# A change to a kernel

A Trainium2 kernel in raw Bass. Each change is traced through the code before it is run; then its result is given, and at the end why.

## The inputs

From the reference program:

~~~python
kernel_name = 'mk_xattn_seq_d1_seqx_r4_5ea32c'
_drawn_inputs = setup_inputs
def setup_inputs(seed: int=0):
    np.random.seed(seed)
    _w = jnp.asarray
    def _rec_inputs():
        import jax
        import jax.numpy as jnp
        _rk = jax.random.key(seed)
        x = -0.000125 + 0.9999 * jax.random.normal(jax.random.fold_in(_rk, 1), (32, 128, 1024), jnp.float32)
        _lenS = 128 - jax.random.randint(jax.random.fold_in(_rk, 7), (32,), 0, max(1, 128 // 4) + 1, jnp.int32)
        _lenS2 = 128 - jax.random.randint(jax.random.fold_in(_rk, 8), (32,), 0, max(1, 128 // 4) + 1, jnp.int32)
        _ctx_4096P = jax.random.normal(jax.random.fold_in(_rk, 11), (32, 16, 1024), jnp.float32)
        _ctx_4096c = jax.random.dirichlet(jax.random.fold_in(_rk, 511), 0.3 * jnp.ones((16,), jnp.float32), (32, 128))
        _ctx_4096t = jnp.einsum('bsk,bkd->bsd', _ctx_4096c, _ctx_4096P)
        _ctx_4096t = _ctx_4096t * jax.lax.rsqrt(jnp.mean(jnp.square(_ctx_4096t)) + 1e-12) * 0.953939
        ctx_4096 = -1.52775e-05 + 0.999936 * (_ctx_4096t + 0.3 * jax.random.normal(jax.random.fold_in(_rk, 611), (32, 128, 1024), jnp.float32))
        return (x, ctx_4096)
    x, ctx_4096 = _rec_inputs()
    def _L0_xattn_setup():
        import jax, jax.numpy as jnp
        import numpy as np
        NUM_HEADS = 8
        EPS = 1e-05
        def _conv1x1(W, b, t):
            return jnp.einsum('oc,bcl->bol', W, t) + b[None, :, None]
        key = jax.random.key(seed)
        ks = jax.random.split(key, 12)
        B, C, E, L = (16, 128, 128, 1024)
        s = lambda k, shape, sc=1.0: jax.random.normal(k, shape, dtype=jnp.float32) * sc
        return {'x': s(ks[0], (B, E, L)), 'y': s(ks[1], (B, C, L)), 'Wq': s(ks[2], (E, C), 0.02), 'bq': jnp.zeros((E,), jnp.float32), 'Wk': s(ks[3], (E, C), 0.02), 'bk': jnp.zeros((E,), jnp.float32), 'Wv': s(ks[4], (E, E), 0.02), 'bv': jnp.zeros((E,), jnp.float32), 'Wo': s(ks[5], (E, E), 0.02), 'bo': jnp.zeros((E,), jnp.float32), 'gn_w': jnp.ones((E,), jnp.float32), 'gn_b': jnp.zeros((E,), jnp.float32)}
    _L0_xattn_all = _L0_xattn_setup()
    _L0_xattn_in = {k: v for k, v in _L0_xattn_all.items() if k in ('Wq', 'bq', 'Wk', 'bk', 'Wv', 'bv', 'Wo', 'bo', 'gn_w', 'gn_b')}
    del _L0_xattn_all
    return {'x': x, 'ctx_4096': ctx_4096, 'L0_xattn_Wq': _L0_xattn_in['Wq'], 'L0_xattn_bq': _L0_xattn_in['bq'], 'L0_xattn_Wk': _L0_xattn_in['Wk'], 'L0_xattn_bk': _L0_xattn_in['bk'], 'L0_xattn_Wv': _L0_xattn_in['Wv'], 'L0_xattn_bv': _L0_xattn_in['bv'], 'L0_xattn_Wo': _L0_xattn_in['Wo'], 'L0_xattn_bo': _L0_xattn_in['bo'], 'L0_xattn_gn_w': _L0_xattn_in['gn_w'], 'L0_xattn_gn_b': _L0_xattn_in['gn_b']}
def setup_inputs(seed=0):
    import zlib
    import numpy as np
    out = dict(_drawn_inputs(seed))
    spreads = {'L0_xattn_bq': (0.0, 0.575),
     'L0_xattn_bk': (0.0, 0.575),
     'L0_xattn_bv': (0.0, 0.678),
     'L0_xattn_bo': (0.0, 0.1),
     'L0_xattn_gn_w': (1.0, 0.2),
     'L0_xattn_gn_b': (0.0, 0.1)}
    factors = {'ctx_4096': 4.089, 'L0_xattn_Wq': 2.903, 'L0_xattn_Wk': 2.724}
    for name, (base, spread) in spreads.items():
        noise = np.random.default_rng([zlib.crc32(name.encode()), seed]).standard_normal(out[name].shape)
        drawn = base * np.exp(spread * noise) if base else spread * noise
        out[name] = jnp.asarray(drawn.astype(out[name].dtype))
    for name, factor in factors.items():
        out[name] = (out[name] * factor).astype(out[name].dtype)
    return out
~~~

## The kernel

This version passes the check below.

~~~python
from contextlib import ExitStack
import concourse.bass as bass
from concourse import mybir
ALU = mybir.AluOpType
ACT = mybir.ActivationFunctionType
F32 = mybir.dt.float32
F32R = mybir.dt.float32r
HEADS = 8
EPS = 1e-5
OFF_HEAD = 1e30
SLOTS = 4
LAGS = 5
EARLY = 2
WARM_UP = 8
FILL = 1
def xattn_groupnorm_kernel(nc, x, yT, weights, biases, columns, out):
    B, E, L = x.shape
    C = yT.shape[2]
    P = 128
    assert E == P and C == P and L % (4 * P) == 0 and B % SLOTS == 0
    DH = E // HEADS
    CH = L // P
    HALF = L // 2
    HCH = CH // 2
    HL = 2 * C + 2
    SCALE = float(E) ** -0.5
    with ExitStack() as ctx:
        def sb(name, shape, dt=F32):
            return ctx.enter_context(nc.sbuf_tensor(name, shape, dt))
        def ps(name, shape, dt=F32):
            return ctx.enter_context(nc.psum_tensor(name, shape, dt))
        def sem(name):
            return ctx.enter_context(nc.semaphore(name))
        y_sb = sb("y_sb", [P, SLOTS, CH, C])
        x_sb = sb("x_sb", [P, SLOTS, L])
        out_sb = sb("out_sb", [P, SLOTS, L])
        hl_sb = sb("hl_sb", [P, SLOTS, CH, HL], F32R)
        lsuma = sb("lsuma", [P, CH // 4, C])
        lsumb = sb("lsumb", [P, CH // 4, C])
        lsum2 = sb("lsum2", [P, CH // 4, C])
        lsum = sb("lsum", [P, 2, C], F32R)
        b2_sb = sb("b2_sb", [P, 2, C], F32R)
        g_sb = sb("g_sb", [P, 2, C])
        s_sb = sb("s_sb", [P, 2])
        p_sb = sb("p_sb", [P, 2, E])
        sbk_sb = sb("sbk_sb", [P, 2, E])
        sc_sb = sb("sc_sb", [P, 2, E])
        a_sb = sb("a_sb", [P, 2, E])
        r_sb = sb("r_sb", [P, 2, E])
        m_sb = sb("m_sb", [P, 2, E + 1])
        smin = sb("smin", [P, 2])
        zsum = sb("zsum", [P, 2])
        zinv = sb("zinv", [P, 2])
        bn = sb("bn", [P, 2, 2, 6])
        mv = sb("mv", [P, 2, 2])
        colsum = sb("colsum", [P, 2])
        st_in = sb("st_in", [P, 2, 3])
        cp = sb("cp", [P, 2])
        nvar = sb("nvar", [P, 2])
        veps = sb("veps", [P, 2])
        rstd = sb("rstd", [P, 2])
        wshift = sb("wshift", [P, 2])
        gain = sb("gain", [P, 3])
        shift = sb("shift", [P, 3])
        w_in = sb("w_in", [P, 4, P])
        wkT, woT, wv = w_in[:, 1, :], w_in[:, 2, :], w_in[:, 3, :]
        wqT = sb("wqT", [P, P])
        ident = sb("ident", [P, P + 1])
        ident_r = sb("ident_r", [P, P], F32R)
        onesn = sb("onesn", [P, P])
        ones_r = sb("ones_r", [P, 2], F32R)
        mask = sb("mask", [P, HEADS, DH])
        diag = sb("diag", [P, 2, E])
        bqB = sb("bqB", [P, E])
        bkB = sb("bkB", [P, E])
        bq_col = sb("bq_col", [P, 1])
        k0 = sb("k0", [P, E])
        cols = sb("cols", [P, 6])
        bq_raw, bk_raw, bv, bo, gn_w, gn_b = cols[:, 0:1], cols[:, 1:2], cols[:, 2:3], cols[:, 3:4], cols[:, 4:5], cols[:, 5:6]
        nhalf = sb("nhalf", [P, 1])
        warm = sb("warm", [P, 1])
        g_ps = ps("g_ps", [P, 512])
        ps_ps = ps("ps_ps", [P, 4, P])
        rm_ps = ps("rm_ps", [P, 512])
        st_ps = ps("st_ps", [P, 512])
        o_ps = ps("o_ps", [P, 2, L])
        row_ps = rm_ps[:, 0:2 * E].rearrange("p (v e) -> p v e", v=2)
        p_ps, sc_ps, r_ps, m_ps = ps_ps[:, 0, :], ps_ps[:, 1, :], rm_ps[:, 0:P], rm_ps[:, 256:256 + E + 1]
        s_ps = g_ps[:, 2 * C:2 * C + 1]
        early_ps = st_ps[:, 4:4 + 2 * EARLY]
        o_last = [g_ps[:, :], ps_ps[:, :, :].rearrange("p a b -> p (a b)")]
        y_in = [sem(f"y_in{k}") for k in range(SLOTS)]
        x_in = [sem(f"x_in{k}") for k in range(SLOTS)]
        out_done = [sem(f"out_done{k}") for k in range(SLOTS)]
        w_loaded = sem("w_loaded")
        c_loaded = sem("c_loaded")
        const_pool = sem("const_pool")
        const_dve = sem("const_dve")
        rows_ready = sem("rows_ready")
        bq_copied = sem("bq_copied")
        bk_copied = sem("bk_copied")
        wq_scaled = sem("wq_scaled")
        k0_ready = sem("k0_ready")
        h_ready = sem("h_ready")
        l_ready = sem("l_ready")
        lsuma_ready = sem("lsuma_ready")
        lsumb_ready = sem("lsumb_ready")
        lsum2_ready = sem("lsum2_ready")
        lsum_ready = sem("lsum_ready")
        hl_ready = sem("hl_ready")
        b2_copied = sem("b2_copied")
        g_ready = sem("g_ready")
        g_copied = sem("g_copied")
        s_copied = sem("s_copied")
        p_ready = sem("p_ready")
        p_copied = sem("p_copied")
        sbk_ready = sem("sbk_ready")
        sc_ready = sem("sc_ready")
        smin_ready = sem("smin_ready")
        exp_done = sem("exp_done")
        zinv_ready = sem("zinv_ready")
        a_ready = sem("a_ready")
        r_ready = sem("r_ready")
        r_copied = sem("r_copied")
        m_ready = sem("m_ready")
        m_copied = sem("m_copied")
        o_ready = sem("o_ready")
        bn_done = sem("bn_done")
        mv_ready = sem("mv_ready")
        pivot_ready = sem("pivot_ready")
        dev_ready = sem("dev_ready")
        q_ready = sem("q_ready")
        st_ready = sem("st_ready")
        nvar_ready = sem("nvar_ready")
        veps_ready = sem("veps_ready")
        rstd_ready = sem("rstd_ready")
        wshift_ready = sem("wshift_ready")
        affine_ready = sem("affine_ready")
        affine_dve = sem("affine_dve")
        normed = sem("normed")
        normed_dve = sem("normed_dve")
        LAST = B - 1
        def live(b):
            return 0 <= b < B
        def loads(b):
            return 16 * (b // SLOTS + 1)
        def batch(dram, b):
            return dram[bass.ds(b, 1)].rearrange("a p l -> p (a l)")
        def half_of(half):
            return slice(half * HALF, (half + 1) * HALF)
        def o_half(b, half):
            return o_last[half] if b == LAST else o_ps[:, b % 2, half_of(half)]
        block = ctx.enter_context(nc.Block())
        @block.sync
        def _(sp):
            def load_y(b):
                if not live(b):
                    return
                if b >= SLOTS:
                    sp.wait_ge(l_ready, 2 * (b - SLOTS + 1))
                sp.dma_start(y_sb[:, b % SLOTS, :, :].rearrange("p j c -> p (j c)"),
                             yT[bass.ds(b, 1)].rearrange("a (p j) c -> p (a j c)", p=P)).then_inc(y_in[b % SLOTS], 16)
            def load_x(b):
                if not live(b):
                    return
                if b >= SLOTS:
                    sp.wait_ge(o_ready, 2 * (b - SLOTS + 1))
                sp.dma_start(x_sb[:, b % SLOTS, :], batch(x, b)).then_inc(x_in[b % SLOTS], 16)
            def store(b):
                if not live(b):
                    return
                if b == LAST:
                    sp.wait_ge(normed_dve, 1)
                    sp.dma_start(batch(out, b)[:, half_of(1)], out_sb[:, b % SLOTS, half_of(1)]).then_inc(out_done[b % SLOTS], 16)
                    return
                sp.wait_ge(normed, b + 1)
                sp.dma_start(batch(out, b), out_sb[:, b % SLOTS, :]).then_inc(out_done[b % SLOTS], 16)
            for b in range(SLOTS):
                load_y(b)
            for t in range(B + LAGS):
                if t >= 1:
                    load_y(t + SLOTS - 1)
                load_x(t)
                store(t - 5)
            for k in range(SLOTS):
                sp.wait_ge(out_done[k], 16 * (B // SLOTS + (k == LAST % SLOTS)))
        @block.gpsimd
        def _(pool):
            nc.gpsimd.memset(nhalf[:, :], -0.5).then_inc(const_pool, 1)
            nc.gpsimd.memset(ident[:, 0:P], 0.0).then_inc(const_pool, 1)
            nc.gpsimd.memset(mask[:, :, :], 0.0).then_inc(const_pool, 1)
            pool.wait_ge(const_pool, 3)
            nc.gpsimd.affine_select(out=ident[:, 0:P], in_=ident[:, 0:P], compare_op=ALU.not_equal, fill=1.0,
                                    base=0, pattern=[[-1, P]], channel_multiplier=1).then_inc(const_pool, 1)
            nc.gpsimd.affine_select(out=mask[:, :, :], in_=mask[:, :, :], compare_op=ALU.is_ge, fill=OFF_HEAD,
                                    base=0, pattern=[[-DH, HEADS], [0, DH]], channel_multiplier=1).then_inc(const_pool, 1)
            pool.wait_ge(const_pool, 5)
            nc.gpsimd.affine_select(out=mask[:, :, :], in_=mask[:, :, :], compare_op=ALU.is_ge, fill=OFF_HEAD,
                                    base=DH - 1, pattern=[[DH, HEADS], [0, DH]], channel_multiplier=-1).then_inc(const_pool, 1)
            def low(b, half):
                return hl_sb[:, b % SLOTS, half * HCH:(half + 1) * HCH, C:2 * C].bitcast(F32)
            def fold_first(b):
                if not EARLY <= b < B:
                    return
                n = b - EARLY
                pool.wait_ge(l_ready, 2 * b + 1)
                if n >= 1:
                    pool.wait_ge(lsum2_ready, n)
                part = low(b, 0)
                nc.gpsimd.tensor_tensor(lsuma[:, :, :], part[:, 0:HCH // 2, :], part[:, HCH // 2:HCH, :],
                                        ALU.add).then_inc(lsuma_ready, 1)
            def fold_second(b):
                if not EARLY <= b < B:
                    return
                n = b - EARLY
                pool.wait_ge(l_ready, 2 * b + 2)
                if n >= 1:
                    pool.wait_ge(lsum2_ready, n)
                part = low(b, 1)
                nc.gpsimd.tensor_tensor(lsumb[:, :, :], part[:, 0:HCH // 2, :], part[:, HCH // 2:HCH, :],
                                        ALU.add).then_inc(lsumb_ready, 1)
            def fold_sum(b):
                if not EARLY <= b < B:
                    return
                n = b - EARLY
                pool.wait_ge(lsuma_ready, n + 1)
                pool.wait_ge(lsumb_ready, n + 1)
                if n >= 1:
                    pool.wait_ge(lsum_ready, n)
                nc.gpsimd.tensor_tensor(lsum2[:, :, :], lsuma[:, :, :], lsumb[:, :, :], ALU.add).then_inc(lsum2_ready, 1)
            def fold_last(b):
                if not EARLY <= b < B:
                    return
                n = b - EARLY
                pool.wait_ge(lsum2_ready, n + 1)
                if n >= 2:
                    pool.wait_ge(g_ready, b - 1)
                nc.gpsimd.tensor_tensor(lsum[:, b % 2, :], lsum2[:, 0, :], lsum2[:, 1, :], ALU.add).then_inc(lsum_ready, 1)
            def inverse_deviation(b):
                if not live(b):
                    return
                pool.wait_ge(veps_ready, b + 1)
                if b >= 2:
                    pool.wait_ge(affine_ready, b - 1)
                nc.gpsimd.tensor_tensor(rstd[:, b % 2:b % 2 + 1], veps[:, b % 2:b % 2 + 1], nhalf[:, :], ALU.pow).then_inc(rstd_ready, 1)
            for t in range(B + LAGS):
                inverse_deviation(t - 5)
                fold_second(t - 1)
                fold_sum(t - 1)
                fold_last(t - 1)
                fold_first(t)
        @block.scalar
        def _(act):
            act.wait_ge(const_pool, 1)
            nc.scalar.activation(warm[:, :], nhalf[:, :], ACT.Exp)
            act.dma_start(cols[:, :], columns).then_inc(c_loaded, 16)
            act.dma_start(w_in[:, :, :].rearrange("p w c -> p (w c)"), weights).then_inc(w_loaded, 16)
            def round_half(b, half):
                if not live(b):
                    return
                if half == 0:
                    act.wait_ge(y_in[b % SLOTS], loads(b))
                    if b >= SLOTS:
                        act.wait_ge(g_ready, b - SLOTS + 1)
                chunks = slice(half * HCH, (half + 1) * HCH)
                nc.scalar.copy(hl_sb[:, b % SLOTS, chunks, 0:C], y_sb[:, b % SLOTS, chunks, :]).then_inc(h_ready, 1)
            def bias_rows():
                act.wait_ge(rows_ready, 1)
                nc.scalar.copy(bqB[:, :], row_ps[:, 0, :]).then_inc(bq_copied, 1)
                nc.scalar.copy(bkB[:, :], row_ps[:, 1, :]).then_inc(bk_copied, 1)
            def copy_cross(b):
                if not live(b):
                    return
                act.wait_ge(hl_ready, b + 1)
                if b >= 2:
                    act.wait_ge(g_copied, b - 1)
                nc.scalar.copy(b2_sb[:, b % 2, :], g_ps[:, C:2 * C]).then_inc(b2_copied, 1)
            def scale_bk(b):
                if not live(b):
                    return
                if b == 0:
                    act.wait_ge(bk_copied, 1)
                act.wait_ge(s_copied, b + 1)
                if b >= 2:
                    act.wait_ge(sc_ready, b - 1)
                nc.scalar.mul(sbk_sb[:, b % 2, :], bkB[:, :], s_sb[:, b % 2:b % 2 + 1]).then_inc(sbk_ready, 1)
            def exponential(b):
                if not live(b):
                    return
                act.wait_ge(smin_ready, b + 1)
                if b >= 2:
                    act.wait_ge(r_ready, b - 1)
                nc.scalar.activation(a_sb[:, b % 2, :], sc_sb[:, b % 2, :], ACT.Exp, bias=smin[:, b % 2:b % 2 + 1], scale=-1.0,
                                     accum_out=zsum[:, b % 2:b % 2 + 1]).then_inc(exp_done, 1)
            def normalise(b):
                if not live(b):
                    return
                act.wait_ge(zinv_ready, b + 1)
                nc.scalar.mul(a_sb[:, b % 2, :], a_sb[:, b % 2, :], zinv[:, b % 2:b % 2 + 1]).then_inc(a_ready, 1)
            def copy_r(b):
                if not live(b):
                    return
                act.wait_ge(r_ready, b + 1)
                if b >= 2:
                    act.wait_ge(m_ready, b - 1)
                nc.scalar.copy(r_sb[:, b % 2, :], r_ps).then_inc(r_copied, 1)
            def gain_and_shift(b):
                if not 0 <= b < LAST:
                    return
                if b == 0:
                    act.wait_ge(c_loaded, 16)
                act.wait_ge(rstd_ready, b + 1)
                nc.scalar.mul(gain[:, b % 2:b % 2 + 1], gn_w, rstd[:, b % 2:b % 2 + 1])
                act.wait_ge(wshift_ready, b + 1)
                nc.scalar.activation(shift[:, b % 2:b % 2 + 1], wshift[:, b % 2:b % 2 + 1], ACT.Identity,
                                     bias=gn_b, scale=rstd[:, b % 2:b % 2 + 1]).then_inc(affine_ready, 1)
            def output(b):
                if not live(b):
                    return
                if b >= SLOTS:
                    act.wait_ge(out_done[b % SLOTS], loads(b - SLOTS))
                if b == LAST:
                    act.wait_ge(affine_dve, 1)
                    nc.scalar.activation(out_sb[:, b % SLOTS, half_of(0)], o_half(b, 0), ACT.Identity,
                                         bias=shift[:, 2:3], scale=gain[:, 2:3]).then_inc(normed, 1)
                    act.wait_ge(normed, B)
                    act.dma_start(batch(out, b)[:, half_of(0)], out_sb[:, b % SLOTS, half_of(0)]).then_inc(out_done[b % SLOTS], 16)
                    return
                act.wait_ge(affine_ready, b + 1)
                nc.scalar.activation(out_sb[:, b % SLOTS, :], o_ps[:, b % 2, :], ACT.Identity,
                                     bias=shift[:, b % 2:b % 2 + 1], scale=gain[:, b % 2:b % 2 + 1]).then_inc(normed, 1)
            for t in range(B + LAGS):
                exponential(t - 3)
                normalise(t - 3)
                gain_and_shift(t - 5)
                scale_bk(t - 2)
                copy_r(t - 3)
                round_half(t, 0)
                output(t - 5)
                if t == 0:
                    round_half(0, 1)
                    bias_rows()
                if t == 1:
                    round_half(1, 1)
                copy_cross(t - 1)
                if t > 1:
                    round_half(t, 1)
        @block.vector
        def _(dve):
            nc.vector.memset(onesn[:, :], -1.0 / E).then_inc(const_dve, 1)
            nc.vector.memset(ones_r[:, :].bitcast(F32), 1.0).then_inc(const_dve, 1)
            nc.vector.memset(hl_sb[:, :, :, 2 * C:HL].bitcast(F32), 1.0).then_inc(const_dve, 1)
            dve.wait_ge(const_pool, 6)
            nc.vector.tensor_copy(ident_r[:, :], ident[:, 0:P]).then_inc(const_dve, 1)
            dve.wait_ge(c_loaded, 16)
            nc.vector.tensor_scalar(diag[:, 0, :], ident[:, 0:P], bq_raw, SCALE * E, ALU.mult, ALU.mult).then_inc(const_dve, 1)
            nc.vector.tensor_scalar(diag[:, 1, :], ident[:, 0:P], bk_raw, -float(E), ALU.mult, ALU.mult).then_inc(const_dve, 1)
            nc.vector.tensor_scalar(bq_col[:, :], bq_raw, -SCALE * L, None, ALU.mult).then_inc(const_dve, 1)
            def rest_half(b, half):
                if not live(b):
                    return
                chunks = slice(half * HCH, (half + 1) * HCH)
                dve.wait_ge(h_ready, 2 * b + 1 + half)
                nc.vector.tensor_tensor(hl_sb[:, b % SLOTS, chunks, C:2 * C], y_sb[:, b % SLOTS, chunks, :],
                                        hl_sb[:, b % SLOTS, chunks, 0:C].bitcast(F32), ALU.subtract).then_inc(l_ready, 1)
            def scale_wq():
                dve.wait_ge(w_loaded, 16)
                nc.vector.tensor_scalar(wqT[:, :], w_in[:, 0, :], -SCALE, None, ALU.mult).then_inc(wq_scaled, 1)
            def mask_and_bias():
                dve.wait_ge(bk_copied, 1)
                dve.wait_ge(const_dve, 7)
                nc.vector.scalar_tensor_tensor(out=k0[:, :], in0=bkB[:, :], scalar=bq_col[:, :],
                                               in1=mask[:, :, :].rearrange("p h d -> p (h d)"),
                                               op0=ALU.mult, op1=ALU.add).then_inc(k0_ready, 1)
            def add_gram(b):
                if not live(b):
                    return
                dve.wait_ge(g_ready, b + 1)
                if b >= 2:
                    dve.wait_ge(p_ready, b - 1)
                nc.vector.tensor_tensor(g_sb[:, b % 2, :], g_ps[:, 0:C], b2_sb[:, b % 2, :].bitcast(F32), ALU.add).then_inc(g_copied, 1)
            def copy_sum(b):
                if not live(b):
                    return
                dve.wait_ge(g_ready, b + 1)
                if b >= 2:
                    dve.wait_ge(sbk_ready, b - 1)
                if b < EARLY:
                    nc.vector.tensor_scalar(s_sb[:, b % 2:b % 2 + 1], s_ps, early_ps[:, 2 * b:2 * b + 1], None, ALU.add).then_inc(s_copied, 1)
                else:
                    nc.vector.tensor_copy(s_sb[:, b % 2:b % 2 + 1], s_ps).then_inc(s_copied, 1)
            def add_query_bias(b):
                if not live(b):
                    return
                if b == 0:
                    dve.wait_ge(bq_copied, 1)
                dve.wait_ge(s_copied, b + 1)
                dve.wait_ge(p_ready, b + 1)
                if b >= 2:
                    dve.wait_ge(sc_ready, b - 1)
                nc.vector.scalar_tensor_tensor(out=p_sb[:, b % 2, :], in0=bqB[:, :], scalar=s_sb[:, b % 2:b % 2 + 1],
                                               in1=p_ps, op0=ALU.mult, op1=ALU.add).then_inc(p_copied, 1)
            def minimum(b):
                if not live(b):
                    return
                if b == 0:
                    dve.wait_ge(k0_ready, 1)
                if b >= 2:
                    dve.wait_ge(exp_done, b - 1)
                dve.wait_ge(sc_ready, b + 1)
                nc.vector.tensor_tensor_reduce(out=sc_sb[:, b % 2, :], in0=sc_ps, in1=k0[:, :], scale=1.0,
                                               scalar=3e38, op0=ALU.add, op1=ALU.min,
                                               accum_out=smin[:, b % 2:b % 2 + 1]).then_inc(smin_ready, 1)
            def invert_sum(b):
                if not live(b):
                    return
                dve.wait_ge(exp_done, b + 1)
                nc.vector.reciprocal(zinv[:, b % 2:b % 2 + 1], zsum[:, b % 2:b % 2 + 1]).then_inc(zinv_ready, 1)
            def fold_matrix(b):
                if not live(b):
                    return
                dve.wait_ge(m_ready, b + 1)
                nc.vector.tensor_tensor_reduce(out=m_sb[:, b % 2, 0:E], in0=m_ps[:, 0:E], in1=ident[:, 0:P], scale=1.0,
                                               scalar=0.0, op0=ALU.add, op1=ALU.add, accum_out=colsum[:, b % 2:b % 2 + 1])
                nc.vector.tensor_tensor(m_sb[:, b % 2, E:E + 1], m_ps[:, E:E + 1], bo, ALU.add).then_inc(m_copied, 1)
            def pivot_column(b):
                if not live(b):
                    return
                dve.wait_ge(x_in[b % SLOTS], loads(b))
                dve.wait_ge(m_copied, b + 1)
                nc.vector.scalar_tensor_tensor(out=st_in[:, (b + 1) % 2, 2:3], in0=colsum[:, b % 2:b % 2 + 1],
                                               scalar=x_sb[:, b % SLOTS, 0:1], in1=m_sb[:, b % 2, E:E + 1],
                                               op0=ALU.mult, op1=ALU.add).then_inc(pivot_ready, 1)
            def statistics_of(b, half):
                if not live(b):
                    return
                dve.wait_ge(o_ready, 2 * b + 1 + half)
                nc.vector.bn_stats(bn[:, b % 2, half, :], o_half(b, half)).then_inc(bn_done, 1)
            def aggregate(b):
                if not live(b):
                    return
                dve.wait_ge(bn_done, 2 * b + 2)
                nc.vector.bn_aggr(mv[:, b % 2, :], bn[:, b % 2, :, :].rearrange("p a b -> p (a b)")).then_inc(mv_ready, 1)
            def deviation(b):
                if not live(b):
                    return
                dve.wait_ge(mv_ready, b + 1)
                nc.vector.tensor_tensor(st_in[:, b % 2, 0:1], mv[:, b % 2, 0:1], cp[:, b % 2:b % 2 + 1], ALU.add).then_inc(dev_ready, 1)
            def square(b):
                if not live(b):
                    return
                dve.wait_ge(dev_ready, b + 1)
                nc.vector.tensor_scalar(st_in[:, b % 2, 1:2], st_in[:, b % 2, 0:1], st_in[:, b % 2, 0:1], mv[:, b % 2, 1:2],
                                        ALU.mult, ALU.add).then_inc(q_ready, 1)
            def negative_variance(b):
                if not live(b):
                    return
                dve.wait_ge(st_ready, b + 2)
                nc.vector.tensor_scalar(nvar[:, b % 2:b % 2 + 1], st_ps[:, 0:1], st_ps[:, 0:1], st_ps[:, 1:2],
                                        ALU.mult, ALU.add).then_inc(nvar_ready, 1)
            def shift_by_pivot(b):
                if not live(b):
                    return
                dve.wait_ge(st_ready, b + 1)
                nc.vector.tensor_tensor(cp[:, b % 2:b % 2 + 1], m_sb[:, b % 2, E:E + 1], st_ps[:, 2:3], ALU.add)
            def weighted_shift(b):
                if not live(b):
                    return
                if b >= 2:
                    dve.wait_ge(affine_ready, b - 1)
                dve.wait_ge(st_ready, b + 2)
                nc.vector.scalar_tensor_tensor(out=wshift[:, b % 2:b % 2 + 1], in0=st_ps[:, 0:1], scalar=cp[:, b % 2:b % 2 + 1],
                                               in1=gn_w, op0=ALU.add, op1=ALU.mult).then_inc(wshift_ready, 1)
            def variance(b):
                if not live(b):
                    return
                dve.wait_ge(nvar_ready, b + 1)
                nc.vector.tensor_scalar(veps[:, b % 2:b % 2 + 1], nvar[:, b % 2:b % 2 + 1], -1.0, EPS,
                                        ALU.mult, ALU.add).then_inc(veps_ready, 1)
            def last_output():
                h = LAST % 2
                dve.wait_ge(rstd_ready, B)
                nc.vector.tensor_tensor(gain[:, 2:3], gn_w, rstd[:, h:h + 1], ALU.mult)
                dve.wait_ge(wshift_ready, B)
                nc.vector.scalar_tensor_tensor(out=shift[:, 2:3], in0=wshift[:, h:h + 1], scalar=rstd[:, h:h + 1],
                                               in1=gn_b, op0=ALU.mult, op1=ALU.add).then_inc(affine_dve, 1)
                dve.wait_ge(out_done[LAST % SLOTS], loads(LAST - SLOTS))
                dve.wait_ge(affine_dve, 1)
                nc.vector.tensor_scalar(out_sb[:, LAST % SLOTS, half_of(1)], o_half(LAST, 1), gain[:, 2:3],
                                        shift[:, 2:3], ALU.mult, ALU.add).then_inc(normed_dve, 1)
            for t in range(B + LAGS):
                copy_sum(t - 2)
                rest_half(t - 1, 1)
                statistics_of(t - 4, 0)
                statistics_of(t - 4, 1)
                add_query_bias(t - 2)
                aggregate(t - 4)
                deviation(t - 4)
                fold_matrix(t - 3)
                square(t - 4)
                pivot_column(t - 3)
                rest_half(t, 0)
                if t == 1:
                    scale_wq()
                if t == 2:
                    mask_and_bias()
                minimum(t - 2)
                negative_variance(t - 4)
                shift_by_pivot(t - 3)
                weighted_shift(t - 4)
                variance(t - 4)
                add_gram(t - 1)
                invert_sum(t - 2)
            last_output()
        @block.tensor
        def _(pe):
            def product(dst, lhsT, rhs, start=True, stop=True, **more):
                return nc.tensor.matmul(dst, lhsT, rhs, start=start, stop=stop, **more)
            def keep_busy(count):
                for _ in range(count):
                    product(o_ps[:, 1, 0:P], onesn[:, :], onesn[:, :])
            def gram(b, half):
                if not live(b):
                    return
                pe.wait_ge(l_ready, 2 * b + 1 + half)
                if half == 0 and b >= 1:
                    pe.wait_ge(g_copied, b)
                    pe.wait_ge(s_copied, b)
                for c in range(half * HCH, (half + 1) * HCH):
                    mm = product(g_ps[:, 0:HL], hl_sb[:, b % SLOTS, c, 0:C], hl_sb[:, b % SLOTS, c, :],
                                 start=(c == 0), stop=(c == CH - 1))
                if half == 1:
                    mm.then_inc(hl_ready, 1)
            def transpose_cross(b):
                if not live(b):
                    return
                pe.wait_ge(b2_copied, b + 1)
                transposed = product(g_ps[:, 0:C], b2_sb[:, b % 2, :], ident_r[:, :], start=False, skip_group_check=True)
                if b < EARLY:
                    for c in range(CH):
                        low = product(early_ps[:, 2 * b:2 * b + 2], hl_sb[:, b, c, C:2 * C], ones_r[:, :],
                                      start=(c == 0), stop=(c == CH - 1))
                    low.then_inc(g_ready, 1)
                else:
                    pe.wait_ge(lsum_ready, b - EARLY + 1)
                    product(g_ps[:, 2 * C:HL], lsum[:, b % 2, :], ones_r[:, :], start=False,
                            skip_group_check=True).then_inc(g_ready, 1)
            def query(b):
                if not live(b):
                    return
                if b == 0:
                    pe.wait_ge(wq_scaled, 1)
                pe.wait_ge(g_copied, b + 1)
                if b >= 1:
                    pe.wait_ge(smin_ready, b)
                product(p_ps, g_sb[:, b % 2, :], wqT[:, :]).then_inc(p_ready, 1)
            def scores(b):
                if not live(b):
                    return
                pe.wait_ge(p_copied, b + 1)
                pe.wait_ge(sbk_ready, b + 1)
                product(sc_ps, p_sb[:, b % 2, :], wkT, stop=False)
                product(sc_ps, wqT[:, :], sbk_sb[:, b % 2, :], start=False).then_inc(sc_ready, 1)
            def softmax_product(b):
                if not live(b):
                    return
                pe.wait_ge(a_ready, b + 1)
                if b >= 1:
                    pe.wait_ge(m_copied, b)
                product(r_ps, a_sb[:, b % 2, :], woT).then_inc(r_ready, 1)
            def value_product(b):
                if not live(b):
                    return
                pe.wait_ge(r_copied, b + 1)
                product(m_ps[:, 0:E], wv, r_sb[:, b % 2, :])
                product(m_ps[:, E:E + 1], r_sb[:, b % 2, :], bv).then_inc(m_ready, 1)
            def input_product(b, half):
                if not live(b):
                    return
                if half == 0:
                    pe.wait_ge(m_copied, b + 1)
                    pe.wait_ge(x_in[b % SLOTS], loads(b))
                    if 2 <= b < LAST:
                        pe.wait_ge(normed, b - 1)
                product(o_half(b, half), m_sb[:, b % 2, 0:E], x_sb[:, b % SLOTS, half_of(half)]).then_inc(o_ready, 1)
            def statistics(b):
                if live(b):
                    pe.wait_ge(q_ready, b + 1)
                if live(b + 1):
                    pe.wait_ge(pivot_ready, b + 2)
                if live(b) or live(b + 1):
                    part = slice(0 if live(b) else 2, 3 if live(b + 1) else 2)
                    product(st_ps[:, part], onesn[:, :], st_in[:, b % 2, part]).then_inc(st_ready, 1)
            pe.wait_ge(const_dve, 1)
            keep_busy(WARM_UP)
            pe.wait_ge(const_dve, 6)
            product(row_ps[:, :, :].rearrange("p v e -> p (v e)"), onesn[:, :],
                    diag[:, :, :].rearrange("p v e -> p (v e)")).then_inc(rows_ready, 1)
            for t in range(B + LAGS):
                input_product(t - 4, 0)
                input_product(t - 4, 1)
                softmax_product(t - 3)
                query(t - 2)
                gram(t - 1, 0)
                value_product(t - 3)
                gram(t - 1, 1)
                scores(t - 2)
                statistics(t - 4)
                transpose_cross(t - 1)
                if t == 1 or t == 2:
                    keep_busy(FILL)
_INS = ['x', 'ctx', 'weights', 'biases', 'columns']
_OUTS = [((32, 128, 1024), 'float32')]
def kernel(x, ctx_4096, L0_xattn_Wq, L0_xattn_bq, L0_xattn_Wk, L0_xattn_bk, L0_xattn_Wv, L0_xattn_bv,
           L0_xattn_Wo, L0_xattn_bo, L0_xattn_gn_w, L0_xattn_gn_b):
    import numpy as _np
    import concourse.bacc as _bacc
    from concourse import mybir as _mybir
    from concourse.bass_utils import run_bass_kernel_spmd as _run
    Wq, Wk, Wv, Wo = (_np.asarray(w) for w in (L0_xattn_Wq, L0_xattn_Wk, L0_xattn_Wv, L0_xattn_Wo))
    laid_out = {
        "x": _np.asarray(x),
        "ctx": _np.swapaxes(_np.asarray(ctx_4096), 1, 2),
        "weights": _np.concatenate([Wq.T, Wk.T, Wo.T, Wv], axis=1),
        "biases": _np.stack([_np.asarray(v) for v in (L0_xattn_bq, L0_xattn_bk)]),
        "columns": _np.stack([_np.asarray(v) for v in (L0_xattn_bq, L0_xattn_bk, L0_xattn_bv, L0_xattn_bo,
                                                       L0_xattn_gn_w, L0_xattn_gn_b)], axis=1),
    }
    nc = _bacc.Bacc("TRN2", target_bir_lowering=False, num_devices=1)
    arrays, args = {}, []
    for name in _INS:
        a = _np.ascontiguousarray(laid_out[name])
        arrays[f"in_{name}_dram"] = a
        args.append(nc.dram_tensor(f"in_{name}_dram", a.shape, _mybir.dt.from_np(a.dtype), kind="ExternalInput").ap())
    for i, (shape, dtype) in enumerate(_OUTS):
        dt = _mybir.dt.from_np(_np.dtype(dtype))
        args.append(nc.dram_tensor(f"out_{i}_dram", shape, dt, kind="ExternalOutput").ap())
    xattn_groupnorm_kernel(nc, *args)
    r = _run(nc, [arrays], core_ids=[0])
    got = tuple(r.results[0][f"out_{i}_dram"] for i in range(len(_OUTS)))
    return got[0]
~~~

## The check

Each version is built for the chip and then run in the instruction-level simulator with its race detector on. The run must end, and the outputs must be finite and agree with the reference within bounds. A version can fail by a data race, a semaphore race, a deadlock, NaN or inf, wrong values, a read of memory that it has not written, or a refusal by the build. The simulator fills memory that was never written with NaN and refuses most reads of bytes that still belong to an earlier tile.

## Change 1, to the kernel above

~~~diff
--- before.py
+++ after.py
@@ -51,7 +51,7 @@
         smin = sb("smin", [P, 2])
         zsum = sb("zsum", [P, 2])
         zinv = sb("zinv", [P, 2])
-        bn = sb("bn", [P, 2, 2, 6])
+        bn = sb("bn", [P, 2, 4, 6])
         mv = sb("mv", [P, 2, 2])
         colsum = sb("colsum", [P, 2])
         st_in = sb("st_in", [P, 2, 3])
@@ -88,7 +88,8 @@
         p_ps, sc_ps, r_ps, m_ps = ps_ps[:, 0, :], ps_ps[:, 1, :], rm_ps[:, 0:P], rm_ps[:, 256:256 + E + 1]
         s_ps = g_ps[:, 2 * C:2 * C + 1]
         early_ps = st_ps[:, 4:4 + 2 * EARLY]
-        o_last = [g_ps[:, :], ps_ps[:, :, :].rearrange("p a b -> p (a b)")]
+        QUARTER = HALF // 2
+        o_last = [g_ps[:, 0:QUARTER], g_ps[:, QUARTER:HALF], ps_ps[:, 0:2, :].rearrange("p a b -> p (a b)"), rm_ps[:, 0:QUARTER]]
         y_in = [sem(f"y_in{k}") for k in range(SLOTS)]
         x_in = [sem(f"x_in{k}") for k in range(SLOTS)]
         out_done = [sem(f"out_done{k}") for k in range(SLOTS)]
@@ -148,8 +149,10 @@
             return dram[bass.ds(b, 1)].rearrange("a p l -> p (a l)")
         def half_of(half):
             return slice(half * HALF, (half + 1) * HALF)
+        def quarter_of(q):
+            return slice(q * QUARTER, (q + 1) * QUARTER)
         def o_half(b, half):
-            return o_last[half] if b == LAST else o_ps[:, b % 2, half_of(half)]
+            return g_ps[:, :] if b == LAST else o_ps[:, b % 2, half_of(half)]
         block = ctx.enter_context(nc.Block())
         @block.sync
         def _(sp):
@@ -170,8 +173,9 @@
                 if not live(b):
                     return
                 if b == LAST:
-                    sp.wait_ge(normed_dve, 1)
-                    sp.dma_start(batch(out, b)[:, half_of(1)], out_sb[:, b % SLOTS, half_of(1)]).then_inc(out_done[b % SLOTS], 16)
+                    for q in (2, 3):
+                        sp.wait_ge(normed_dve, q - 1)
+                        sp.dma_start(batch(out, b)[:, quarter_of(q)], out_sb[:, b % SLOTS, quarter_of(q)]).then_inc(out_done[b % SLOTS], 16)
                     return
                 sp.wait_ge(normed, b + 1)
                 sp.dma_start(batch(out, b), out_sb[:, b % SLOTS, :]).then_inc(out_done[b % SLOTS], 16)
@@ -183,7 +187,7 @@
                 load_x(t)
                 store(t - 5)
             for k in range(SLOTS):
-                sp.wait_ge(out_done[k], 16 * (B // SLOTS + (k == LAST % SLOTS)))
+                sp.wait_ge(out_done[k], 16 * (B // SLOTS + 2 * (k == LAST % SLOTS)))
         @block.gpsimd
         def _(pool):
             nc.gpsimd.memset(nhalf[:, :], -0.5).then_inc(const_pool, 1)
@@ -329,7 +333,7 @@
                 act.wait_ge(affine_ready, b + 1)
                 nc.scalar.activation(out_sb[:, b % SLOTS, :], o_ps[:, b % 2, :], ACT.Identity,
                                      bias=shift[:, b % 2:b % 2 + 1], scale=gain[:, b % 2:b % 2 + 1]).then_inc(normed, 1)
-            for t in range(B + LAGS):
+            for t in range(B):
                 exponential(t - 3)
                 normalise(t - 3)
                 gain_and_shift(t - 5)
@@ -345,6 +349,28 @@
                 copy_cross(t - 1)
                 if t > 1:
                     round_half(t, 1)
+            b = LAST
+            exponential(b - 2)
+            normalise(b - 2)
+            scale_bk(b - 1)
+            gain_and_shift(b - 4)
+            copy_r(b - 2)
+            output(b - 4)
+            exponential(b - 1)
+            copy_cross(b)
+            normalise(b - 1)
+            scale_bk(b)
+            copy_r(b - 1)
+            gain_and_shift(b - 3)
+            output(b - 3)
+            exponential(b)
+            normalise(b)
+            copy_r(b)
+            gain_and_shift(b - 2)
+            output(b - 2)
+            gain_and_shift(b - 1)
+            output(b - 1)
+            output(b)
         @block.vector
         def _(dve):
             nc.vector.memset(onesn[:, :], -1.0 / E).then_inc(const_dve, 1)
@@ -434,13 +460,19 @@
             def statistics_of(b, half):
                 if not live(b):
                     return
+                if b == LAST:
+                    for q in (2 * half, 2 * half + 1):
+                        dve.wait_ge(o_ready, 2 * b + max(1, q))
+                        nc.vector.bn_stats(bn[:, b % 2, q, :], o_last[q]).then_inc(bn_done, 1)
+                    return
                 dve.wait_ge(o_ready, 2 * b + 1 + half)
                 nc.vector.bn_stats(bn[:, b % 2, half, :], o_half(b, half)).then_inc(bn_done, 1)
             def aggregate(b):
                 if not live(b):
                     return
-                dve.wait_ge(bn_done, 2 * b + 2)
-                nc.vector.bn_aggr(mv[:, b % 2, :], bn[:, b % 2, :, :].rearrange("p a b -> p (a b)")).then_inc(mv_ready, 1)
+                parts = 4 if b == LAST else 2
+                dve.wait_ge(bn_done, 2 * b + parts)
+                nc.vector.bn_aggr(mv[:, b % 2, :], bn[:, b % 2, 0:parts, :].rearrange("p a b -> p (a b)")).then_inc(mv_ready, 1)
             def deviation(b):
                 if not live(b):
                     return
@@ -474,6 +506,8 @@
             def variance(b):
                 if not live(b):
                     return
+                if b >= 2:
+                    dve.wait_ge(rstd_ready, b - 1)
                 dve.wait_ge(nvar_ready, b + 1)
                 nc.vector.tensor_scalar(veps[:, b % 2:b % 2 + 1], nvar[:, b % 2:b % 2 + 1], -1.0, EPS,
                                         ALU.mult, ALU.add).then_inc(veps_ready, 1)
@@ -486,9 +520,10 @@
                                                in1=gn_b, op0=ALU.mult, op1=ALU.add).then_inc(affine_dve, 1)
                 dve.wait_ge(out_done[LAST % SLOTS], loads(LAST - SLOTS))
                 dve.wait_ge(affine_dve, 1)
-                nc.vector.tensor_scalar(out_sb[:, LAST % SLOTS, half_of(1)], o_half(LAST, 1), gain[:, 2:3],
-                                        shift[:, 2:3], ALU.mult, ALU.add).then_inc(normed_dve, 1)
-            for t in range(B + LAGS):
+                for q in (2, 3):
+                    nc.vector.tensor_scalar(out_sb[:, LAST % SLOTS, quarter_of(q)], o_last[q], gain[:, 2:3],
+                                            shift[:, 2:3], ALU.mult, ALU.add).then_inc(normed_dve, 1)
+            for t in range(B):
                 copy_sum(t - 2)
                 rest_half(t - 1, 1)
                 statistics_of(t - 4, 0)
@@ -511,6 +546,58 @@
                 variance(t - 4)
                 add_gram(t - 1)
                 invert_sum(t - 2)
+            b = LAST
+            copy_sum(b - 1)
+            statistics_of(b - 3, 0)
+            rest_half(b, 1)
+            add_query_bias(b - 1)
+            statistics_of(b - 3, 1)
+            aggregate(b - 3)
+            fold_matrix(b - 2)
+            minimum(b - 1)
+            deviation(b - 3)
+            pivot_column(b - 2)
+            square(b - 3)
+            invert_sum(b - 1)
+            negative_variance(b - 3)
+            variance(b - 3)
+            copy_sum(b)
+            weighted_shift(b - 3)
+            add_gram(b)
+            statistics_of(b - 2, 0)
+            add_query_bias(b)
+            fold_matrix(b - 1)
+            statistics_of(b - 2, 1)
+            minimum(b)
+            shift_by_pivot(b - 2)
+            pivot_column(b - 1)
+            invert_sum(b)
+            aggregate(b - 2)
+            statistics_of(b - 1, 0)
+            deviation(b - 2)
+            square(b - 2)
+            statistics_of(b - 1, 1)
+            negative_variance(b - 2)
+            variance(b - 2)
+            fold_matrix(b)
+            shift_by_pivot(b - 1)
+            aggregate(b - 1)
+            pivot_column(b)
+            deviation(b - 1)
+            weighted_shift(b - 2)
+            square(b - 1)
+            statistics_of(b, 0)
+            negative_variance(b - 1)
+            shift_by_pivot(b)
+            weighted_shift(b - 1)
+            variance(b - 1)
+            statistics_of(b, 1)
+            aggregate(b)
+            deviation(b)
+            square(b)
+            negative_variance(b)
+            variance(b)
+            weighted_shift(b)
             last_output()
         @block.tensor
         def _(pe):
@@ -582,6 +669,10 @@
                     pe.wait_ge(x_in[b % SLOTS], loads(b))
                     if 2 <= b < LAST:
                         pe.wait_ge(normed, b - 1)
+                if b == LAST and half == 1:
+                    for q in (2, 3):
+                        product(o_last[q], m_sb[:, b % 2, 0:E], x_sb[:, b % SLOTS, quarter_of(q)]).then_inc(o_ready, 1)
+                    return
                 product(o_half(b, half), m_sb[:, b % 2, 0:E], x_sb[:, b % SLOTS, half_of(half)]).then_inc(o_ready, 1)
             def statistics(b):
                 if live(b):
@@ -596,7 +687,7 @@
             pe.wait_ge(const_dve, 6)
             product(row_ps[:, :, :].rearrange("p v e -> p (v e)"), onesn[:, :],
                     diag[:, :, :].rearrange("p v e -> p (v e)")).then_inc(rows_ready, 1)
-            for t in range(B + LAGS):
+            for t in range(B):
                 input_product(t - 4, 0)
                 input_product(t - 4, 1)
                 softmax_product(t - 3)
@@ -609,6 +700,32 @@
                 transpose_cross(t - 1)
                 if t == 1 or t == 2:
                     keep_busy(FILL)
+            b = LAST
+            input_product(b - 3, 0)
+            query(b - 1)
+            input_product(b - 3, 1)
+            softmax_product(b - 2)
+            gram(b, 0)
+            value_product(b - 2)
+            scores(b - 1)
+            gram(b, 1)
+            input_product(b - 2, 0)
+            statistics(b - 3)
+            transpose_cross(b)
+            softmax_product(b - 1)
+            input_product(b - 2, 1)
+            query(b)
+            value_product(b - 1)
+            scores(b)
+            input_product(b - 1, 0)
+            input_product(b - 1, 1)
+            softmax_product(b)
+            statistics(b - 2)
+            value_product(b)
+            input_product(b, 0)
+            statistics(b - 1)
+            input_product(b, 1)
+            statistics(b)
 _INS = ['x', 'ctx', 'weights', 'biases', 'columns']
 _OUTS = [((32, 128, 1024), 'float32')]
 def kernel(x, ctx_4096, L0_xattn_Wq, L0_xattn_bq, L0_xattn_Wk, L0_xattn_bk, L0_xattn_Wv, L0_xattn_bv,
~~~

### Trace

**Step 1. The diff, in order.**
- `bn` grows from [P,2,2,6] to [P,2,4,6], 96 bytes more per partition.
- `o_last` becomes four 256-column views: two in `g_ps`, one in `ps_ps` (blocks 0:2), one in `rm_ps[:, 0:256]`.
- `quarter_of` is new; `o_half(LAST, ·)` returns all of `g_ps`.
- SP: the last store is two quarter DMAs on `normed_dve` 1 and 2; the final `out_done` count changes.
- ACT, DVE, PE: loops stop at t=31, followed by hand-ordered tails with b=31.
- `statistics_of` and `aggregate` use four parts at LAST, counting `o_ready` and `bn_done`.
- `variance` gains a wait on `rstd_ready`.
- `last_output` writes two quarters; `input_product(LAST, 1)` is two matmuls.

**Step 2. Is every call made exactly once?** At t=31 the loops reach PE input 27, softmax/value 28, query/scores 29, gram/cross 30, statistics 27. The PE tail adds input 28–31 (both halves), softmax/value 29–31, query/scores 30–31, gram and cross 31, statistics 28–31. DVE adds statistics_of, aggregate, deviation, square, negative_variance, variance and weighted_shift for 28–31; fold, pivot and shift_by_pivot for 29–31; copy_sum, bias, minimum and invert for 30–31; add_gram 31 and rest_half(31,1). ACT adds exp/normalise/copy_r 29–31, scale_bk 30–31, cross 31, gain 27–30, output 27–31. Nothing is missing or doubled.

**Step 3. Counts at LAST.** `o_ready` is 62 after batch 30. Half 0 gives 63, the quarters 64 and 65. The waits `2 * b + max(1, q)` are 63, 63, 64, 65, so q=0 and q=1 both wait for the one matmul filling `g_ps`. `bn_done` reaches 62+4=66, and `aggregate` waits 66. Slot 3 of `out_done` gets 7 earlier stores plus three DMAs: 160 = 16*(8+2). The other slots wait for 128. The total of all in-flight DMAs is waited, so a partial count cannot satisfy it. ACT's `normed` wait is B=32, with one increment per output.

**Step 4. Do the new PSUM views hit live data or a busy bank?** `input_product(31,0)` waits `m_copied` 32. On DVE, fold(31) follows copy_sum(31), add_gram(31), bias(31) and minimum(31), the last readers of `g_ps`, `p_ps` and `sc_ps`. `copy_cross(31)` preceded g_ready 32. `copy_r(31)` ended before value(31), through `r_copied`, and fold(31) itself read `m_ps`. All three banks are free. DVE then reads `ps_ps` while PE may write `rm_ps`; the Trainium skill's PSUM page makes collisions a matter of bank and quadrant, and these are different banks. At the end ACT reads `g_ps` while DVE reads `ps_ps` and `rm_ps`. Each output is at most 512 fp32 in one bank, with start=True.

**Step 5. Can `st_ps` be overwritten before it is read?** statistics(b) needs square(b) and pivot(b+1).
- statistics(29): square(29) and pivot(30) follow negative_variance(28), weighted_shift(28) and shift_by_pivot(29).
- statistics(30): square(30) follows negative_variance(29), shift_by_pivot(30) and weighted_shift(29), the last by one line.
- statistics(31): square(31) follows negative_variance(30), shift_by_pivot(31) and weighted_shift(30).

The DVE queue is strict FIFO, and the awaited increments come from instructions after the readers. For `st_in`, pivot(31) writes slot 0 column 2 after shift_by_pivot(30) waited `st_ready` 31, past statistics(28). deviation(31) writes slot 1 after `st_ready` 32, past statistics(29).

**Step 6. `cp`, which has no increment.** shift_by_pivot(31) overwrites slot 1 after weighted_shift(29); shift_by_pivot(30) follows weighted_shift(28). For the read, shift_by_pivot(30) precedes aggregate(30), whose `mv_ready` deviation(30) awaits; 29 and 31 have the same order. This supplies a semaphore wait behind the write, which is one of the cures the skill's Vector engine page names for a same-engine read-after-write.

**Step 7. `veps` against Pool.** variance(28) now comes before weighted_shift(28), so protection through affine order may be lost. The new wait `rstd_ready, b - 1` means inverse_deviation(b-2) has read that slot. In the loop, variance(2) at t=6 waits for 1, produced at Pool t=5, whose folds need only earlier DVE trips. variance(31) waits 30, inverse_deviation(29), which needs veps 30 and affine 28. No cycle there.

**Step 8. Other slot reuse.** input(29) writes `o_ps` slot 1 after normed 28 and m_copied 30, the latter after statistics_of(27). input(30) waits normed 29 and m_copied 31, after statistics_of(28). fold(31) writes `m_sb` slot 1 after m_ready 32, behind input(29) on PE, and after shift_by_pivot(29). `bn` slot 0: statistics_of(30,0) follows aggregate(28); slot 1: statistics_of(31,0) follows aggregate(29). invert_sum(31) waits exp_done 32, which follows normalise(29) on ACT.

**Step 9. Do the tails deadlock?**
- PE gram(31,0) needs copy_sum(30), first on the DVE tail; gram(31,1) needs rest_half(31,1), held only by input(28,0).
- minimum(30) needs scores(30), ahead of gram(31,1).
- statistics(28) needs square(28) and pivot(29), both before negative_variance(28).
- copy_sum(31) needs transpose_cross(31), which needs copy_cross(31); ACT reaches that after output(27) and exp(30). Output 27 needs veps 28 and wshift 28, both from the loop.
- query(31) needs add_gram(31), then scores(31) needs bias(31). value(30) needs copy_r(30), behind scale_bk(31), whose `s_copied` 32 is already given.
- exp(31) sits behind output(28), which needs wshift 29, issued before add_gram(31).
- input(30) needs output(28); softmax(31) needs normalise(31), fed by invert_sum(31), earlier than negative_variance(29).
- fold(31) waits value(31), which needs copy_r(31), placed before gain(29). gain(29) needs weighted_shift(29), after fold(31).
- weighted_shift(31) waits affine_ready 30, from gain(29). Pool reaches fold_last(31) after inverse_deviation(27), fed by the loop.

All chains end.

**Step 10. Values.** Four equal 256-element statistics combine to the same mean and variance as two of 512. Batches below LAST read only `bn[..., 0:2, :]`, both written. Quarters 2 and 3 cover columns 512–1023, ACT's half covers 0–511.

**Step 11. Weighing.** The riskiest access is statistics(30) overwriting `st_ps` while weighted_shift(29) was moved late; it closes on `square(b - 1)` standing directly after `weighted_shift(b - 2)`, with PE waiting `q_ready`. The `rm_ps` quarter closes on `m_copied` 32. No fault was found, so the version is expected to pass.

Verdict before the run: it passes the check (chance of passing: 91 in 100).

### Result

The version passed the check. It also gave the right result on a Trainium2 chip.

## Why change 1 passed

A near version failed with a data race:

~~~text
RaceCondition: Single-core race (core 0)
READ(cp) without proper synchronization with prior op WRITE(cp) which is DVE instruction #665, but this READ is only synchronized with DVE instructions through #664.
Prior Instruction I-2935 : DVE TensorTensor wait:S[st_ready]>=31 out=[dt.float32@cp_set:[[2, 128], [1, 1]]] in=[dt.float32@m_sb_set+128:[[258, 128], [1, 1]], dt.float32@st_ps_set+2:[[512, 128], [1, 1]]] op=AluOpType.add 
Current Instruction I-2940 : DVE TensorTensor wait:S[mv_ready]>=31 out=[dt.float32@st_in_set:[[6, 128], [1, 1]]] in=[dt.float32@mv_set:[[4, 128], [1, 1]], dt.float32@cp_set:[[2, 128], [1, 1]]] op=AluOpType.add  update:S[dev_ready]++1
~~~

From that version to this one (the hunks that bear on the fault; 7 others are left out):

~~~diff
--- before.py
+++ after.py
@@ -576,6 +581,6 @@
             variance(b - 2)
             fold_matrix(b)
+            shift_by_pivot(b - 1)
             aggregate(b - 1)
-            shift_by_pivot(b - 1)
             pivot_column(b)
             deviation(b - 1)
~~~

`shift_by_pivot` writes `cp` with no `then_inc`, and `deviation` reads it next on the same engine after waiting only on `mv_ready`. The write is covered only if it is issued before the instruction whose increment that wait observes. This version has `shift_by_pivot(b - 1)` directly before `aggregate(b - 1)`; `aggregate` increments `mv_ready`, and `deviation(b - 1)` waits for 31. The Vector queue is in order, so that increment also covers the earlier `cp` write.

The near version had the two lines swapped. The message matches it: I-2935, `wait:S[st_ready]>=31`, writes column 0 of `cp`, which is `shift_by_pivot(30)`. I-2940, `wait:S[mv_ready]>=31`, is `deviation(30)`. The write is DVE instruction #665 and the read is synchronized only through #664, which the swapped order makes `aggregate(30)`.

The deciding rule comes from the message and from the Trainium skill's Vector engine page: program order does not make a same-engine read-after-write safe. For batches 29 and 31 the tail also issues the shift before the aggregate. In the kernel before the change, `shift_by_pivot(t - 3)` ran one trip ahead of that batch's `aggregate(t - 4)`, which gave the same cover.

The trace in hindsight. Step 6 decided it: "shift_by_pivot(30) precedes aggregate(30), whose `mv_ready` deviation(30) awaits". That is exactly the order the near version lacked. Recounted: `o_ready` reaches 65, `bn_done` 66, `out_done[3]` 160, and the `mv_ready` wait for batch 30 is 31. Step 11 named `st_ps` before `weighted_shift(29)` as the riskiest access; it is closed as stated, but the near version's run shows that `cp`, whose cover also rests on one line's order, is the place where a swap was caught. The simulator pass settles the doubts on deadlock, slot reuse and the new `rm_ps` and `ps_ps` quarters for the checker; the separate chip run gave the right result.

To carry over. When a Vector queue is reordered by hand, find each write without its own increment and check that it stands before the instruction whose increment its reader waits for, as `cp` must stand before `aggregate`.
